# A change to a kernel

A Trainium2 kernel in raw Bass. Each change is traced through the code before it is run; then its result is given, and at the end why.

## The inputs

From the reference program:

~~~python
kernel_name = 'mk_flamingo_gated_d2_seqx_r8_3d45a7'
~~~

The reference program's inputs, by name, type and shape:

~~~text
x: float32 [8, 128, 512]
ctx_4096: float32 [8, 128, 512]
mask_1x1xSxS2_ff0: float32 [1, 1, 128, 128]
g_xattn: float32 [2]
g_ffn: float32 [2]
L0_ffn_W_base: float32 [512, 512]
L0_ffn_b_base: float32 [512]
L0_ffn_W_gate: float32 [8, 512]
L0_ffn_A: float32 [8, 16, 512]
L0_ffn_B: float32 [8, 512, 16]
L1_xattn_Wq: float32 [4096, 512]
L1_xattn_Wk: float32 [1024, 512]
L1_xattn_Wv: float32 [1024, 512]
L1_xattn_Wo: float32 [512, 4096]
L1_xattn_q_norm_w: float32 [128]
L1_xattn_k_norm_w: float32 [128]
L1_ffn_lora_A: float32 [8, 16, 512]
L1_ffn_lora_B: float32 [8, 512, 16]
L1_ffn_W: float32 [512, 512]
L1_ffn_bias: float32 [512]
L1_ffn_lora_weights: float32 [8]
~~~

## The kernel

This version passes the check below. Parts that the changes do not touch are left out, as marked.

~~~python
from contextlib import ExitStack
import concourse.bass as bass
from concourse import mybir
F32 = mybir.dt.float32
F32R = mybir.dt.float32r
ALU = mybir.AluOpType
ACT = mybir.ActivationFunctionType
AX = mybir.AxisListType
P = 128
B = 8
D = 512
CH = D // P
G = 8
HG = 4
E = 8
R = 16
ER = E * R
TOPK = 9
BL = P // 32
NEG = -(2.0 ** 127)
LN_EPS = 1e-5
RMS_EPS = 1e-5
(K_FWD, V_RE, V_IM, W_RE, W_IM, C_INV1, C_INV2, O_INV1, O_INV2, IDENT) = range(10)
N_DFT = 10
def need(eng, sem, value, hold=False):
    if isinstance(value, int) and value <= 0:
        return
    eng.wait_ge(sem, value)
    if hold and not isinstance(value, int):
        eng.nop(nofuse=True)
def cols(start, n):
    return slice(start, start + n) if isinstance(start, int) else bass.ds(start, n)
def flamingo_kernel(nc, x, ctx_n, ctx_t, mask, gates, dft_d, wbase_d, wag_d, bb_d, bcat_d,
                    wq_d, wkv_d, wo_d, qn_d, kn_d, lA_d, lB_d, lw_d, w1_d, b1_d, out):
    N = G * B
    RING = 4
    WKV_AT, WO_AT = 0, 3
    WQ_AT = {1: (0,), 2: (1,), 4: (2,), 5: (3,)}
    FIRST_WQ_AT = {4: (0, 1), 5: (2, 3)}
    FOLD = N - B
    STAT, BIAS, TURN, FEED = N - B + 4, N - B + 5, N - B + 5, N - B + 6
    with ExitStack() as top:
        def sem(name):
            return top.enter_context(nc.semaphore(name))
        def sb(name, shape, dt=F32):
            return top.enter_context(nc.sbuf_tensor(name, shape, dt))
        pair = [top.enter_context(nc.psum_tensor(f"pair{i}", [P, 1024], F32)) for i in range(4)]
        bank = [pair[i // 2][:, i % 2 * 512:(i % 2 + 1) * 512] for i in range(8)]
        with ExitStack() as first:
            def early(name, shape):
                return first.enter_context(nc.sbuf_tensor(name, shape, F32))
# ... lines 52 to 115 left out
        with ExitStack() as routing:
            wag = routing.enter_context(nc.sbuf_tensor("wag", [P, CH, ER + E], F32))
# ... lines 118 to 148 left out
        def turned_rows(b):
            return n2T[:] if b < B - 1 else dft[:, W_IM:W_IM + CH, :].rearrange("p m t -> p (m t)")
        def q_spectrum(b):
            return base_bank if b == 1 else corr_bank
        def n2_bank(b):
            return wi_bank if b < B - 1 else route_bank
        s_bank = bank[0].rearrange("p (i t) -> p i t", i=BL)
        o_bank, y_bank = bank[6], bank[7]
        def buf(n):
            return 1 + (n % 2 if n >= 3 else 0)
        def last_in_buf(n):
            return n if n < 3 else (0 if n == 3 else n - 1)
        def q_bank(n):
            return bank[2 * buf(n)]
        def kv_bank(n):
            return pair[buf(n)][:, HG * P:(HG + 2) * P]
        def qk_bank(n):
            return pair[buf(n)][:, 0:(HG + 1) * P].rearrange("p (h t) -> p h t", h=HG + 1)
        def v_bank(n):
            return pair[buf(n)][:, (HG + 1) * P:(HG + 2) * P]
        def queries(n, i):
            return qkT[n % 2][:, i, 0:HG, :].rearrange("p h y -> p (h y)")
        qk_dram = [nc.dram_tensor(f"qk_scratch{i}", (BL, P // BL, BL, (HG + 1) * P // BL), F32, kind="Internal").ap()
                   for i in range(2)]
        p_dram = [nc.dram_tensor(f"p_scratch{i}", (BL, P // BL, BL, HG * P // BL), F32, kind="Internal").ap()
# ... lines 174 to 176 left out
        CUTS = (0, 1, 3, B)
# ... lines 178 to 225 left out
        g_hi = sem("a_g_high")
        g_lo = sem("a_g_low")
        ct_hi = sem("a_ctx_turned_high")
        ct_lo = sem("a_ctx_turned_low")
        ld_wq = [sem(f"c_wq_loaded{c}") for c in range(CH)]
        ld_wo = [sem(f"c_wo_loaded{h}") for h in range(HG)]
        ld_wkv = sem("c_wkv_loaded")
        ld_mask = sem("c_mask_loaded")
        ld_norm = [sem("c_q_norm_loaded"), sem("c_k_norm_loaded")]
        wq_h = sem("c_wq_high")
        wq_l = sem("c_wq_low")
        wkv_h = sem("c_wkv_high")
        wkv_l = sem("c_wkv_low")
        wqk_done = sem("c_wqk")
        wo_h = sem("c_wo_high")
        wo_l = sem("c_wo_low")
        s_done = sem("c_scores")
        qkv_done = sem("c_qkv")
        qk_turned = sem("c_qk_blocks_turned")
        p_turned = sem("c_prob_blocks_turned")
        qk_out = [sem(f"c_qk_blocks_written{i}") for i in range(2)]
        p_out = [sem(f"c_prob_blocks_written{i}") for i in range(2)]
        qk_in = [sem(f"c_qk_exchanged{i}") for i in range(2)]
        p_in = [sem(f"c_probs_exchanged{i}") for i in range(2)]
        o_done = sem("c_o")
        y_done = sem("c_y")
        o_h = sem("c_o_high")
        p_h = sem("c_p_high")
        exped = sem("c_exp")
        qk_sq = sem("c_qk_squared")
        k_h = sem("c_keys_scaled")
        v_h = sem("c_v_high")
        y_add = sem("c_y_added")
        masked = sem("c_scores_masked")
        maxed = sem("c_max")
        p_l = sem("c_p_low")
        o_l = sem("c_o_low")
        recip = sem("c_sum_reciprocal")
        qk_ss = sem("c_qk_squares_summed")
        v_l = sem("c_v_low")
        qk_nat = sem("c_qk_normed")
        normed = sem("c_probs_normed")
        qk_eps = sem("c_qk_eps")
        qk_root = sem("c_qk_root")
        ld_d = [sem(f"d_loaded{i}") for i in range(5)]
        coefd = sem("d_coef")
        folded = sem("d_folded")
        we_sum = sem("d_weight_sum")
        we_h = sem("d_weight_high")
        we_l = sem("d_weight_low")
        d_stats = sem("d_stats")
        d_root = sem("d_root")
        d_norm = sem("d_norm")
        d_bias = sem("d_bias")
        turned = sem("d_turned")
        t_h = sem("d_turned_high")
        t_l = sem("d_turned_low")
        mm = sem("d_product")
        ysum = sem("d_y")
        stored = [sem("d_stored0"), sem("d_stored1")]
        PICK = 4
        WARM = 10
        ROUTE = 6
        H = P // 2
        def xb(b):
            return xres[:, b * D:(b + 1) * D]
        def has(b):
            return 0 <= b < B
        def on(n):
            return 0 <= n < N
        def batch(n, first):
            return n - first if 0 <= n - first < B else None
        def chunk(n, first):
            return n - first if 0 <= n - first < CH else None
        def at(n):
            return slice(n % B * P, (n % B + 1) * P)
        def slots(slot):
            for n in range(1, FEED + B + 1):
                slot(n)
        def wkv_at(n):
            return on(n) and on(n + B) and n == (3 if n < B else n // B * B + WKV_AT)
        def wq_at(n):
            if not on(n) or not on(n + B):
                return ()
            return (FIRST_WQ_AT if n < B else WQ_AT).get(n % B, ())
        def landed(n):
            return 16 * (n // 2 + 1)
        with nc.Block() as block:
            @block.sync
            def _(sp):
                def load_batches(i):
                    a, z = CUTS[i], CUTS[i + 1]
                    sp.dma_start(xres[:, a * D:z * D].rearrange("p (b d) -> p b d", d=D),
                                 x[a:z].rearrange("b p d -> p b d")).then_inc(ld_x[i], 16)
                def load_ctx(b):
                    need(sp, k_fwd, 3 * (b - 1))
                    sp.dma_start(ctxn[:, b % 2, :], ctx_n[b]).then_inc(ld_c[b % 2], 16)
                def load_turned_ctx(b):
                    need(sp, ct_lo, b)
                    sp.dma_start(ctxt[:].rearrange("p c t -> p (c t)"), ctx_t[b]).then_inc(ld_ct, 16)
                load_batches(0)
                sp.dma_start(dft[:, 0:V_IM + 1, :], dft_d[:, 0:V_IM + 1, :]).then_inc(ld_dft[0], 16)
                load_ctx(0)
                sp.dma_start(dft[:, V_IM + 1:N_DFT, :], dft_d[:, V_IM + 1:N_DFT, :]).then_inc(ld_dft[1], 16)
                load_batches(1)
                load_ctx(1)
                sp.dma_start(gates_in[:], gates[:]).then_inc(ld_g, 16)
                load_turned_ctx(0)
                sp.dma_start(wag[:], wag_d[:]).then_inc(ld_w[1], 16)
                sp.dma_start(wbase[:], wbase_d[:]).then_inc(ld_w[0], 16)
                sp.dma_start(bb[:], bb_d[:]).then_inc(ld_w[3], 16)
                sp.dma_start(bcat[:], bcat_d[:]).then_inc(ld_w[2], 16)
                load_ctx(2)
                load_batches(2)
                load_ctx(3)
                load_turned_ctx(1)
                sp.dma_start(wkv_raw[:], wkv_d[0]).then_inc(ld_wkv, 16)
                for c in range(CH):
                    sp.dma_start(wq_raw[:, c, :], wq_d[c]).then_inc(ld_wq[c], 16)
                sp.dma_start(norm_w[:, 0:1], qn_d[:]).then_inc(ld_norm[0], 16)
                sp.dma_start(norm_w[:, 1:2], kn_d[:]).then_inc(ld_norm[1], 16)
                for b in range(3, B):
                    if b > 3:
                        load_ctx(b)
                    load_turned_ctx(b - 1)
                load_turned_ctx(B - 1)
                sp.wait_ge(corr, B)
                for h in range(HG):
                    sp.dma_start(wo_raw[:, h, :], wo_d[h]).then_inc(ld_wo[h], 16)
                def load_wkv(g):
                    sp.wait_ge(wkv_l, 2 * g)
                    sp.dma_start(wkv_raw[:], wkv_d[g]).then_inc(ld_wkv, 16)
                def load_wq(g, c):
                    sp.wait_ge(wq_l, CH * (g - 1) + c + 1)
                    sp.dma_start(wq_raw[:, c, :], wq_d[CH * g + c]).then_inc(ld_wq[c], 16)
                def load_wo(g, h):
                    sp.wait_ge(wo_l, HG * (g - 1) + h + 1)
                    sp.dma_start(wo_raw[:, h, :], wo_d[HG * g + h]).then_inc(ld_wo[h], 16)
                def write_blocks(n, tile, dram, turned, read, done):
                    sp.wait_ge(turned, n + 1)
                    if n >= 2:
                        sp.wait_ge(read[n % 2], landed(n - 2))
                    q = P // BL
                    for i in range(BL):
                        sp.dma_start(dram[n % 2][:, :, i, :].rearrange("j z r -> z j r"),
                                     tile[i * q:(i + 1) * q, :].rearrange("z (j r) -> z j r", j=BL)).then_inc(
                                         done[n % 2], 16)
                def write_qk(n):
                    write_blocks(n, qk_blocks, qk_dram, qk_turned, qk_in, qk_out)
                def write_probs(n):
                    write_blocks(n, p_blocks, p_dram, p_turned, p_in, p_out)
                def read_qk(n):
                    sp.wait_ge(qk_out[n % 2], BL * landed(n))
                    need(sp, s_done, n - 1)
                    sp.dma_start(qkT[n % 2][:].rearrange("p i h y -> p (i h y)"),
                                 qk_dram[n % 2].rearrange("j z i r -> (j z) (i r)")).then_inc(qk_in[n % 2], 16)
                def read_probs(n):
                    sp.wait_ge(p_out[n % 2], BL * landed(n))
                    need(sp, p_h, n)
                    need(sp, p_l, n)
                    sp.dma_start(pTf[:], p_dram[n % 2].rearrange("j z h r -> (j z) (h r)")).then_inc(p_in[n % 2], 16)
                load_wkv(1)
                for c in range(CH):
                    load_wq(1, c)
                sp.wait_ge(w_fwd, 2 * B)
                sp.dma_start(maskt, mask[:]).then_inc(ld_mask, 16)
                for n in range(-1, N + 1):
                    g, b = n // B, n % B
                    if on(n + 1):
                        write_qk(n + 1)
                    if on(n - 1):
                        write_probs(n - 1)
                    if on(n + 1):
                        read_qk(n + 1)
                    if on(n - 1):
                        read_probs(n - 1)
                    if n > 0 and g + 2 < G:
                        if wkv_at(n - 1):
                            load_wkv(g + 2)
                        for c in wq_at(n - 1):
                            load_wq(g + 2, c)
                    if n > 0 and g + 1 < G and b == WO_AT + 1:
                        for h in range(HG):
                            load_wo(g + 1, h)
                    if n == (G - 2) * B + WKV_AT + 1:
                        sp.dma_start(lw[:], lw_d[:]).then_inc(ld_d[2], 16)
                        sp.wait_ge(wkv_l, 2 * G)
                        sp.dma_start(lA, lA_d[:]).then_inc(ld_d[0], 16)
                        sp.dma_start(lBc, lB_d[:]).then_inc(ld_d[1], 16)
                    if n == (G - 2) * B + 6:
                        sp.wait_ge(wq_l, CH * G)
                        sp.dma_start(w1[:], w1_d[:]).then_inc(ld_d[3], 16)
                    if n == (G - 1) * B + WO_AT + 1:
                        sp.wait_ge(wo_l, HG * G)
                        sp.dma_start(bg, b1_d[:]).then_inc(ld_d[4], 16)
                for b in range(B):
                    sp.wait_ge(ysum, b + 1)
                    if b >= 2:
                        sp.wait_ge(stored[b % 2], 16 * (b // 2))
                    sp.dma_start(out[b], y[b % 2]).then_inc(stored[b % 2], 16)
                for i in range(2):
                    sp.wait_ge(stored[i], 16 * B // 2)
            @block.gpsimd
            def _(pool):
                pool.memset(prod1[:, 0:P], 0.0).then_inc(zeros, 1)
                pool.memset(neghalf[:], -0.5).then_inc(consts, 1)
                pool.memset(ninth[:], NEG).then_inc(consts, 1)
                pool.memset(lg[:], NEG).then_inc(consts, 1)
                pool.memset(two[:], NEG).then_inc(consts, 1)
                pool.wait_ge(consts, 4)
                def scale_and_shift(stats, root, norm, mv, sc, n):
                    pool.wait_ge(stats, 2 * n + 2)
                    pool.tensor_scalar(mv[:, 1:2], mv[:, 1:2], LN_EPS, None, ALU.add).then_inc(root, 1)
                    pool.wait_ge(root, 3 * n + 1)
                    need(pool, norm, n)
                    pool.tensor_tensor(sc[:, 0:1], mv[:, 1:2], neghalf[:, 0:1], ALU.pow).then_inc(root, 1)
                    pool.wait_ge(root, 3 * n + 2)
                    pool.tensor_scalar(sc[:, 1:2], mv[:, 0:1], sc[:, 0:1], -1.0, ALU.mult,
                                       ALU.mult).then_inc(root, 1)
                def f_scale(b):
                    scale_and_shift(f_stats, f_root, f_norm, f_mv, f_sc, b)
                def h_scale(b):
                    scale_and_shift(h_stats, h_root, h_norm, h_mv, h_sc, b)
                def g_scale(b):
                    scale_and_shift(g_stats, g_root, g_norm, g_mv, g_sc, b)
                def low_turned_ctx(b):
                    here = slice(b * P, (b + 1) * P)
                    pool.wait_ge(ct_hi, b + 1)
                    pool.tensor_tensor(cT_lo[:, :, here], ctxt[:], cT_hi[:, :, here].bitcast(F32),
                                       ALU.subtract).then_inc(ct_lo, 1)
                def low_rows(b):
                    here = slice(b * P, (b + 1) * P)
                    pool.wait_ge(g_hi, b + 1)
                    pool.tensor_tensor(nT_lo[:, :, here], turned_rows(b).rearrange("p (c t) -> p c t", c=CH),
                                       nT_hi[:, :, here].bitcast(F32), ALU.subtract).then_inc(g_lo, 1)
                def add_bias(b):
                    if b == 0:
                        pool.wait_ge(bias_gated, 1)
                    pool.wait_ge(h_norm, b + 1)
                    pool.tensor_tensor(xb(b), xb(b), bb[:], ALU.add).then_inc(h_bias, 1)
                def lag_weights(b):
                    pool.wait_ge(picked, PICK * b + 4)
                    pool.tensor_tensor(wlagn[:], wlag[:], wrec[:].unsqueeze(2).broadcast_to([P, CH, P]),
                                       ALU.mult).then_inc(w_norm, 1)
                def sums(b):
                    pool.wait_ge(o_prod, 4 * b + 2)
                    pool.tensor_tensor(op[0][:], op[0][:], op[1][:], ALU.add).then_inc(o_sum, 1)
                    pool.wait_ge(o_prod, 4 * b + 4)
                    pool.tensor_tensor(op[2][:], op[2][:], op[3][:], ALU.subtract).then_inc(o_sum, 1)
                def low_wkv(g, halves=(0, 1)):
                    pool.wait_ge(wkv_h, g + 1)
                    for i in halves:
                        w = slice(i * D, (i + 1) * D)
                        pool.tensor_tensor(wkv_lo[g % 2][:, w], wkv_raw[:, w], wkv_hi[g % 2][:, w].bitcast(F32),
                                           ALU.subtract).then_inc(wkv_l, 1)
                def low_wq(g, c):
                    k = g % 2 * CH + c
                    pool.wait_ge(wq_h, CH * g + c + 1)
                    if g == 1 and c == 0:
                        pool.wait_ge(w_fwd, 2 * B)
                        pool.wait_ge(h_out, B)
                        pool.wait_ge(h_bias, B)
                    pool.tensor_tensor(wq_lo[k], wq_raw[:, c, :], wq_hi[k].bitcast(F32),
                                       ALU.subtract).then_inc(wq_l, 1)
                def low_wo(g, h):
                    pool.wait_ge(wo_h, HG * g + h + 1)
                    if g == 0 and h == 0:
                        pool.wait_ge(w_norm, B)
                        pool.wait_ge(h_out, B)
                    pool.tensor_tensor(wo_lo[:, h, :], wo_raw[:, h, :], wo_hi[:, h, :].bitcast(F32),
                                       ALU.subtract).then_inc(wo_l, 1)
                def norm_probs(n):
                    need(pool, recip, n + 1)
                    pool.tensor_tensor(prob[:], prob[:], erec[:].unsqueeze(2).broadcast_to([P, BL, P]),
                                       ALU.mult).then_inc(normed, 1)
                def inverse_norms(n):
                    need(pool, qk_ss, n + 1)
                    pool.tensor_scalar(qkse[:], qkss[:], P * RMS_EPS, None, ALU.add).then_inc(qk_eps, 1)
                    need(pool, qk_eps, n + 1)
                    need(pool, qk_nat, n)
                    pool.tensor_tensor(qkr[:], qkse[:], neghalf[:, 0:HG + 1], ALU.pow).then_inc(qk_root, 1)
                def a_slot(b):
                    if b == 3:
                        low_wkv(0)
                    if b in (4, 5):
                        for c in (2 * b - 8, 2 * b - 7):
                            low_wq(0, c)
                    if b > 0:
                        low_turned_ctx(b)
                    lag_weights(b)
                    if b == 0:
                        f_scale(2)
                        low_turned_ctx(0)
                    if has(b - 2):
                        add_bias(b - 2)
                    if has(b - 1):
                        h_scale(b - 1)
                    if has(b - 3):
                        low_rows(b - 3)
                    if has(b - 2):
                        g_scale(b - 2)
                    sums(b)
                    if b > 0 and has(b + 2):
                        f_scale(b + 2)
                def slot(n):
                    g = n // B
                    if on(n - 1):
                        norm_probs(n - 1)
                    b = batch(n, STAT)
                    if b is not None:
                        k = b % 2
                        pool.wait_ge(d_stats, 2 * b + 2)
                        pool.tensor_scalar(d_mv[:, k, 1:2], d_mv[:, k, 1:2], LN_EPS, None,
                                           ALU.add).then_inc(d_root, 1)
                        pool.wait_ge(d_root, 2 * b + 1)
                        pool.tensor_tensor(d_rstd[:, k:k + 1], d_mv[:, k, 1:2], neghalf[:, 0:1],
                                           ALU.pow).then_inc(d_root, 1)
                    if n == 1:
                        low_wo(0, 0)
                    if n == 2:
                        g_scale(B - 1)
                        low_wo(0, 2)
                    if n == 3:
                        low_rows(B - 1)
                    if n >= B and wkv_at(n):
                        low_wkv(g + 1)
                    for c in wq_at(n):
                        low_wq(g + 1, c)
                    if on(n) and n > B and n % B == WO_AT:
                        for h in range(HG):
                            low_wo(g, h)
                    if on(n + 2):
                        inverse_norms(n + 2)
                    if n == 1:
                        low_wo(0, 1)
                    if n == 2:
                        low_wo(0, 3)
                    if n < B and wkv_at(n):
                        low_wkv(g + 1)
                    c = chunk(n, FOLD + 2)
                    if c is not None:
                        pool.wait_ge(we_h, c + 1)
                        pool.tensor_tensor(we_lo[:, c, :], w1[:, c, :], we_hi[:, c, :].bitcast(F32),
# ... lines 569 to 596 left out
            def _(act):
                def normalise(dst, b, sc, root, done):
                    act.wait_ge(root, 3 * b + 3)
                    act.activation(dst, xb(b), ACT.Identity, bias=sc[:, 1:2], scale=sc[:, 0:1]).then_inc(done, 1)
                def high_turned_ctx(b):
                    act.wait_ge(ld_ct, 16 * b + 16)
                    act.activation(cT_hi[:, :, b * P:(b + 1) * P], ctxt[:], ACT.Copy).then_inc(ct_hi, 1)
                def copy_spectrum(b):
                    need(act, c_prod, 2 * b)
                    act.wait_ge(k_fwd, 3 * b + 1)
                    act.activation(kfa[:, 0, :], k_banks[0], ACT.Copy).then_inc(k_copied, 1)
                def copy_swapped(b):
                    act.activation(kfa[0:H, 1, :], k_banks[0][H:P, :], ACT.Copy).then_inc(k_copied, 1)
                    act.activation(kfa[H:P, 1, :], k_banks[0][0:H, :], ACT.Copy).then_inc(k_copied, 1)
                def copy_quarter(b, i):
                    need(act, o_prod, 4 * (b - 1))
                    act.wait_ge(k_fwd, 3 * b + 2 + i)
                    act.activation(kfb[:, b % 2 * 2 + i, :], k_banks[1 - i], ACT.Copy).then_inc(k_copied, 1)
                def lag_exponents(b):
                    act.wait_ge(picked, PICK * b + 1)
                    act.activation(ntop[:], top8[:, :, 0], ACT.Copy, scale=-1.0).then_inc(top_neg, 1)
                    act.wait_ge(top_neg, b + 1)
                    act.wait_ge(picked, PICK * b + 2)
                    for j in range(CH):
                        act.activation(corr_bank[:, j * P:(j + 1) * P], corr_bank[:, j * P:(j + 1) * P], ACT.Exp,
                                       bias=ntop[:, j:j + 1]).then_inc(e_lag, 1)
                def copy_lags(b):
                    act.wait_ge(w_trans, b + 1)
                    act.activation(wT[:], wi_bank, ACT.Copy).then_inc(w_copied, 1)
                def copy_rows(b):
                    act.wait_ge(h_trans, b + 1)
                    act.activation(n1T[:].rearrange("p c t -> p (c t)"), h_bank, ACT.Copy).then_inc(h_copied, 1)
                def route_exponents(b):
                    act.wait_ge(h_step, ROUTE * b + 2)
                    act.activation(two[:, 0:2], lg8[:, 0:2], ACT.Copy).then_inc(h_exp, 1)
                    act.activation(nlg[:], lg8[:, 0:1], ACT.Copy, scale=-1.0).then_inc(h_exp, 1)
                    act.wait_ge(h_exp, 3 * b + 2)
                    act.activation(eg, lg[:, 0:E], ACT.Exp, bias=nlg[:]).then_inc(h_exp, 1)
                def copy_hw(b):
                    act.wait_ge(hw_trans, b + 1)
                    act.activation(hwT[:], h_bank[:, 0:P], ACT.Copy).then_inc(hw_copied, 1)
                def high_rows(b):
                    act.wait_ge(g_trans, b + 1)
                    need(act, g_lo, b)
                    act.activation(turned_rows(b), n2_bank(b), ACT.Copy).then_inc(g_copied, 1)
                    act.wait_ge(g_copied, b + 1)
                    act.activation(nT_hi[:, :, b * P:(b + 1) * P], turned_rows(b).rearrange("p (c t) -> p c t", c=CH),
                                   ACT.Copy).then_inc(g_hi, 1)
                def high_wkv(g):
                    act.wait_ge(ld_wkv, 16 * g + 16)
                    need(act, qkv_done, B * (g - 1))
                    if g == 1:
                        act.wait_ge(f_out, B)
                    act.activation(wkv_hi[g % 2][:], wkv_raw[:], ACT.Copy).then_inc(wkv_h, 1)
                def high_wq(g, c):
                    act.wait_ge(ld_wq[c], 16 * g + 16)
                    need(act, qkv_done, B * (g - 1))
                    if g == 1 and c == 0:
                        act.wait_ge(h_out, B)
                    act.activation(wq_hi[g % 2 * CH + c], wq_raw[:, c, :], ACT.Copy).then_inc(wq_h, 1)
                def high_wo(g, h):
                    act.wait_ge(ld_wo[h], 16 * g + 16)
                    need(act, y_done, B * g)
                    if g == 0 and h == 0:
                        act.wait_ge(o_prod, 4 * B)
                    act.activation(wo_hi[:, h, :], wo_raw[:, h, :], ACT.Copy).then_inc(wo_h, 1)
                def high_out(n):
                    need(act, o_done, n + 1)
                    need(act, y_done, n)
                    act.activation(oT_hi[:], o_bank, ACT.Copy).then_inc(o_h, 1)
                def high_probs(n):
                    act.wait_ge(p_in[n % 2], landed(n))
                    need(act, o_done, n)
                    act.activation(pT_hi[:], pTf[:], ACT.Copy).then_inc(p_h, 1)
                def exponents(n):
                    need(act, maxed, n + 1)
                    need(act, p_turned, n)
                    for i in range(BL):
                        t = act.activation(prob[:, i, :], score[:, i, :], ACT.Exp, bias=nmax[:, i:i + 1],
                                           accum_out=esum[:, i:i + 1])
                    t.then_inc(exped, 1)
                def squares(n):
                    need(act, qkv_done, n + 1)
                    need(act, qk_ss, n)
                    act.activation(qksq[:], qk_bank(n), ACT.Square).then_inc(qk_sq, 1)
                def scale_keys(n):
                    act.wait_ge(qk_in[n % 2], landed(n))
                    need(act, s_done, n)
                    act.activation(kT[:].rearrange("p (i y) -> p i y", i=BL), qkT[n % 2][:, :, HG, :], ACT.Copy,
                                   scale=wqk[:]).then_inc(k_h, 1)
                def high_v(n):
                    need(act, qkv_done, n + 1)
                    need(act, o_done, n - 3)
                    if n >= 3:
                        act.wait_ge(qk_nat, n + 1)
                    act.activation(v_hi[:, n % RING, :], v_bank(n), ACT.Copy).then_inc(v_h, 1)
                def high_batch(b):
                    act.wait_ge(turned, b + 1)
                    act.activation(tT_hi[:, :, b * P:(b + 1) * P], t_bank.rearrange("p (c t) -> p c t", c=CH),
                                   ACT.Copy).then_inc(t_h, 1)
# ... lines 697 to 735 left out
                def slot(n):
                    g, b, c = n // B, n % B, chunk(n, FOLD + 2)
                    if on(n - 3):
                        high_out(n - 3)
                    if on(n) and n > B and b == WO_AT:
                        for h in range(HG):
                            high_wo(g, h)
                    if on(n) and n < N - 2:
                        scale_keys(n)
                    if n == 2:
# ... lines 746 to 749 left out
                    if on(n - 2):
                        high_probs(n - 2)
                    if n > 2 and on(n + 1):
                        high_v(n + 1)
                    if wkv_at(n):
# ... lines 755 to 757 left out
                    if c is not None:
                        act.wait_ge(we_sum, c + 1)
                        act.wait_ge(qkv_done, N - 4)
                        act.activation(we_hi[:, c, :], w1[:, c, :], ACT.Copy).then_inc(we_h, 1)
                    if on(n + 2) and n != 2:
                        squares(n + 2)
                    if n == 1:
                        for h in range(HG):
                            high_wo(0, h)
                    if n == 2:
                        normalise(n2[:], B - 1, g_sc, g_root, g_norm)
                    if on(n + 1) and n >= N - 3:
                        scale_keys(n + 1)
                    if on(n):
# ... lines 772 to 814 left out
            def _(pe):
                def three_pass(out, l_hi, l_lo, r_hi, r_lo, start, stop):
                    pe.matmul(out, l_hi, r_hi, start=start, stop=False)
                    pe.matmul(out, l_hi, r_lo, start=False, stop=False)
                    return pe.matmul(out, l_lo, r_hi, start=False, stop=stop)
                def q_transform(b):
                    pe.wait_ge(f_norm, b + 1)
                    if b >= 2:
                        pe.wait_ge(picked, PICK * b - 1)
                    pe.matmul(q_spectrum(b), dft[:, K_FWD, :], nx[:], start=True, stop=True).then_inc(q_fwd, 1)
                def ctx_transform(b, i):
                    if i == 0:
                        pe.wait_ge(ld_c[b % 2], 16 * (b // 2) + 16)
                    need(pe, k_copied, (5 * b, 5 * b - 1, 5 * b + 3)[i])
                    pe.matmul(k_banks[i % 2], dft[:, K_FWD + i, :], ctxn[:, b % 2, :], start=True,
                              stop=True).then_inc(k_fwd, 1)
                def correlation(b):
                    pe.wait_ge(c_prod, 2 * b + 2)
                    if b == 1:
                        pe.wait_ge(picked, PICK * b - 1)
                    for j in range(CH):
                        w = slice(j * P, (j + 1) * P)
                        pe.matmul(corr_bank[:, w], prod1[:, w], dft[:, C_INV1, :], start=True, stop=False)
                        t = pe.matmul(corr_bank[:, w], prod2[:, w], dft[:, C_INV2, :], start=False, stop=True)
                    t.then_inc(corr, 1)
                def turn_hw(b):
                    pe.wait_ge(h_step, ROUTE * (b + 1))
                    pe.wait_ge(h_copied, b + 1)
                    pe.transpose(h_bank[:, 0:P], hw[:], dft[:, IDENT, :]).then_inc(hw_trans, 1)
                def inverse(b):
                    pe.wait_ge(o_sum, 2 * b + 2)
                    pe.matmul(wr_bank, dft[:, O_INV1, :], op[0][:], start=True, stop=False)
                    pe.matmul(wr_bank, dft[:, O_INV2, :], op[2][:], start=False, stop=True).then_inc(f_out, 1)
                def base_products(b, chunks=range(CH)):
                    need(pe, h_added, b)
                    for c in chunks:
                        pe.matmul(base_bank, n1T[:, c, :], wbase[:, c, :], start=(c == 0), stop=False)
                def routed_product(b):
                    pe.wait_ge(hw_copied, b + 1)
                    pe.matmul(base_bank, hwT[:], bcat[:], start=False, stop=True).then_inc(h_out, 1)
                def turn_lags(b):
                    pe.wait_ge(w_norm, b + 1)
                    need(pe, g_copied, b - 2)
                    need(pe, o_prod, 4 * b)
                    for j in range(CH):
                        t = pe.transpose(wi_bank[:, j * P:(j + 1) * P], wlagn[:, j, :], dft[:, IDENT, :])
                    t.then_inc(w_trans, 1)
                def lag_transforms(b):
                    pe.wait_ge(w_copied, b + 1)
                    need(pe, f_added, b)
                    pe.matmul(wr_bank, dft[:, W_RE, :], wT[:], start=True, stop=True).then_inc(w_fwd, 1)
                    pe.matmul(wi_bank, dft[:, W_IM, :], wT[:], start=True, stop=True).then_inc(w_fwd, 1)
                def turn_rows(b):
                    pe.wait_ge(h_norm, b + 1)
                    need(pe, hw_copied, b)
                    for c in range(CH):
                        t = pe.transpose(h_bank[:, c * P:(c + 1) * P], n1[:, c * P:(c + 1) * P], dft[:, IDENT, :])
                    t.then_inc(h_trans, 1)
# ... lines 873 to 939 left out
                def project_qkv(n):
                    project_q(n, range(CH))
                    project_kv(n).then_inc(qkv_done, 1)
# ... lines 943 to 955 left out
                def probs_v(n):
                    need(pe, p_h, n + 1)
                    need(pe, p_l, n + 1)
                    need(pe, o_h, n)
                    need(pe, o_l, n)
                    if n == 0:
                        pe.wait_ge(h_added, B)
                    three_pass(o_bank, v_hi[:, n % RING, :], v_lo[:, n % RING, :],
                               pT_hi[:], pT_lo[:], True, True).then_inc(o_done, 1)
                def fold(c, n):
                    if c == 0:
                        pe.wait_ge(ld_d[0], 16)
                        pe.wait_ge(coefd, 2)
                    need(pe, we_sum, c)
                    pe.matmul(fold_bank, lA[:, c * P:(c + 1) * P], lBc, start=True, stop=True).then_inc(folded, 1)
# ... lines 971 to 995 left out
                def a_slot(b):
# ... lines 997 to 1014 left out
                    if b == B - 2:
                        project_kv(0)
                    if b >= 2 and has(b + 2):
                        ctx_transform(b + 2, 0)
                    if has(b - 1):
# ... lines 1020 to 1099 left out
            def _(dve):
                def statistics(b, stat, mv, done, root):
                    spread(b, stat, done)
                    moments(b, stat, mv, done, root)
                def spread(b, stat, done):
                    need(dve, done, 2 * b)
                    dve.bn_stats(stat[:], xb(b)).then_inc(done, 1)
                def moments(b, stat, mv, done, root):
                    dve.wait_ge(done, 2 * b + 1)
                    need(dve, root, 3 * b)
                    dve.bn_aggr(mv[:], stat[:]).then_inc(done, 1)
                def f_first(b):
                    spread(b, f_stat, f_stats)
                def f_last(b):
                    moments(b, f_stat, f_mv, f_stats, f_root)
                def f_statistics(b):
                    if b == CUTS[2]:
                        dve.wait_ge(ld_x[2], 16)
                    f_first(b)
                    f_last(b)
                def corr_product(b, i):
                    if i == 0:
                        dve.wait_ge(q_fwd, b + 1)
                        dve.wait_ge(k_copied, 5 * b + 3)
                    dve.tensor_tensor((prod1, prod2)[i][:], q_spectrum(b), kfa[:, i, :], ALU.mult).then_inc(c_prod, 1)
# ... lines 1125 to 1136 left out
                    for j in range(CH):
                        t = dve.match_replace(rest9[:, j, :], ninth[:, j, :], rest8[:, j, :], NEG)
                    t.then_inc(lag9, 1)
                    dve.wait_ge(lag9, 2 * b + 2)
                    dve.wait_ge(e_lag, CH * b + CH)
                    need(dve, w_norm, b)
                    for j in range(CH):
                        t = dve.scalar_tensor_tensor(wlag[:, j, :], rest9[:, j, :], NEG,
                                                     corr_bank[:, j * P:(j + 1) * P],
                                                     ALU.is_equal, ALU.mult, accum_out=wsum[:, j:j + 1])
                    t.then_inc(picked, 1)
                    dve.wait_ge(picked, PICK * b + 3)
                    dve.reciprocal(wrec[:], wsum[:]).then_inc(picked, 1)
                def add_lagged(b):
                    dve.wait_ge(f_out, b + 1)
                    dve.scalar_tensor_tensor(xb(b), wr_bank, gate[:, 0:1], xb(b), ALU.mult, ALU.add).then_inc(f_added, 1)
                    dve.wait_ge(f_added, b + 1)
                    statistics(b, h_stat, h_mv, h_stats, h_root)
                def add_routed(b):
                    dve.wait_ge(h_out, b + 1)
                    dve.wait_ge(h_bias, b + 1)
                    dve.scalar_tensor_tensor(xb(b), base_bank, gate[:, 1:2], xb(b), ALU.mult, ALU.add).then_inc(h_added, 1)
                    dve.wait_ge(h_added, b + 1)
                    statistics(b, g_stat, g_mv, g_stats, g_root)
                def out_products(b):
                    k = b % 2 * 2
                    dve.wait_ge(k_copied, 5 * b + 5)
                    need(dve, f_out, b)
                    dve.wait_ge(w_fwd, 2 * b + 1)
                    dve.tensor_tensor(op[0][:], wr_bank, kfb[:, k, :], ALU.mult).then_inc(o_prod, 1)
                    dve.wait_ge(w_fwd, 2 * b + 2)
                    dve.tensor_tensor(op[1][:], wi_bank, kfb[:, k + 1, :], ALU.mult).then_inc(o_prod, 1)
                    dve.tensor_tensor(op[2][:], wr_bank, kfb[:, k + 1, :], ALU.mult).then_inc(o_prod, 1)
                    dve.tensor_tensor(op[3][:], wi_bank, kfb[:, k, :], ALU.mult).then_inc(o_prod, 1)
                def route_first(b):
                    n = ROUTE * b
                    dve.wait_ge(h_low, b + 1)
                    dve.tensor_copy(lg[:, 0:E], route_bank[:, ER:ER + E]).then_inc(h_step, 1)
                    dve.wait_ge(h_step, n + 1)
                    dve.max(lg8[:], lg[:, 0:E]).then_inc(h_step, 1)
                def route_last(b):
                    n = ROUTE * b
                    dve.wait_ge(h_exp, 3 * b + 1)
                    dve.match_replace(lgr[:], two[:], lg[:], NEG).then_inc(h_step, 1)
                    dve.wait_ge(h_step, n + 3)
                    dve.wait_ge(h_exp, 3 * b + 3)
                    dve.scalar_tensor_tensor(rw[:], lgr[:, 0:E], NEG, eg, ALU.is_equal, ALU.mult,
                                             accum_out=rsum[:]).then_inc(h_step, 1)
                    dve.wait_ge(h_step, n + 4)
                    dve.reciprocal(rrec[:], rsum[:]).then_inc(h_step, 1)
                    dve.wait_ge(h_step, n + 5)
                    dve.scalar_tensor_tensor(hw[:].rearrange("p (e r) -> p e r", e=E),
                                             route_bank[:, 0:ER].rearrange("p (e r) -> p e r", e=E), rrec[:],
                                             rw[:].unsqueeze(2).broadcast_to([P, E, R]), ALU.mult,
                                             ALU.mult).then_inc(h_step, 1)
                def route(b):
                    route_first(b)
                    route_last(b)
                def add_out(n):
                    b = n % B
                    need(dve, y_done, n + 1)
                    need(dve, y_add, n)
                    dve.scalar_tensor_tensor(xb(b), y_bank, gate[:, 2:3], xb(b),
                                             ALU.mult, ALU.add).then_inc(y_add, 1)
                    if batch(n + 4, STAT) is not None:
                        k = b % 2
                        dve.wait_ge(y_add, n + 1)
                        if b >= 2:
                            dve.wait_ge(d_norm, b - 1)
                        dve.bn_stats(d_stat[:, k, :], xb(b)).then_inc(d_stats, 1)
                        dve.wait_ge(d_stats, 2 * b + 1)
                        dve.bn_aggr(d_mv[:, k, :], d_stat[:, k, :]).then_inc(d_stats, 1)
                def mask_and_max(n):
                    need(dve, s_done, n + 1)
                    need(dve, exped, n)
                    dve.tensor_tensor(score[:], s_bank, maskt,
                                      ALU.add).then_inc(masked, 1)
                    need(dve, masked, n + 1)
                    dve.tensor_reduce(nmax[:], score[:], AX.X, ALU.max, negate=True).then_inc(maxed, 1)
                def low_probs(n):
                    need(dve, p_h, n + 1)
                    dve.tensor_tensor(pT_lo[:], pTf[:], pT_hi[:].bitcast(F32), ALU.subtract).then_inc(p_l, 1)
                def turn_probs(n):
                    need(dve, normed, n + 1)
                    if n > 0:
                        dve.wait_ge(p_out[(n - 1) % 2], BL * landed(n - 1))
                    dve.transpose(p_blocks[:].rearrange("p (j i y) -> p i j y", j=BL, i=BL),
                                  prob[:].rearrange("p i (j z) -> p i j z", j=BL)).then_inc(p_turned, 1)
                def low_out(n):
                    need(dve, o_h, n + 1)
                    dve.tensor_tensor(oT_lo[:], o_bank, oT_hi[:].bitcast(F32), ALU.subtract).then_inc(o_l, 1)
                def reciprocals(n):
                    need(dve, exped, n + 1)
                    need(dve, normed, n)
                    dve.reciprocal(erec[:], esum[:]).then_inc(recip, 1)
                def sum_squares(n):
                    need(dve, qk_sq, n + 1)
                    need(dve, qk_eps, n)
                    dve.tensor_reduce(qkss[:], qksq[:], AX.X, ALU.add).then_inc(qk_ss, 1)
                def low_v(n):
                    need(dve, v_h, n + 1)
                    dve.tensor_tensor(v_lo[:, n % RING, :], v_bank(n), v_hi[:, n % RING, :].bitcast(F32),
                                      ALU.subtract).then_inc(v_l, 1)
                def scale_qk(n):
                    need(dve, qk_root, n + 1)
                    need(dve, qk_turned, n)
                    dve.tensor_tensor(qkn[:], qk_bank(n), qkr[:].unsqueeze(2).broadcast_to([P, HG + 1, P]),
                                      ALU.mult).then_inc(qk_nat, 1)
                def turn_qk(n):
                    need(dve, qk_nat, n + 1)
                    if n > 0:
                        dve.wait_ge(qk_out[(n - 1) % 2], BL * landed(n - 1))
                    dve.transpose(qk_blocks[:].rearrange("p (j h y) -> p h j y", j=BL, h=HG + 1),
                                  qkn[:].rearrange("p h (j z) -> p h j z", j=BL)).then_inc(qk_turned, 1)
                def add_batch(b):
                    dve.wait_ge(mm, b + 1)
                    dve.wait_ge(d_bias, b + 1)
                    if b >= 2:
                        dve.wait_ge(stored[b % 2], 16 * (b // 2))
                    dve.scalar_tensor_tensor(y[b % 2], f_banks[b % 2], gate[:, 3:4], xb(b),
                                             ALU.mult, ALU.add).then_inc(ysum, 1)
                def low_batch(b):
                    dve.wait_ge(t_h, b + 1)
                    dve.tensor_tensor(tT_lo[:, :, b * P:(b + 1) * P], t_bank.rearrange("p (c t) -> p c t", c=CH),
                                      tT_hi[:, :, b * P:(b + 1) * P].bitcast(F32), ALU.subtract).then_inc(t_l, 1)
                def norm_batch(b):
                    k = b % 2
                    if b == 0:
                        dve.wait_ge(wo_l, HG * G)
                    dve.wait_ge(d_root, 2 * b + 2)
                    if b >= 3:
                        dve.wait_ge(turned, b - 2)
                    dve.tensor_scalar(n3[b % 3], xb(b), d_mv[:, k, 0:1], d_rstd[:, k:k + 1],
                                      ALU.subtract, ALU.mult).then_inc(d_norm, 1)
                def constants():
                    dve.wait_ge(ld_dft[1], 16)
                    dve.tensor_copy(ident[:], dft[:, IDENT, :]).then_inc(ident_done, 1)
                    dve.wait_ge(tanhed, 1)
                    dve.wait_ge(ld_w[3], 16)
                    dve.tensor_scalar(bb[:], bb[:], gate[:, 1:2], None, ALU.mult).then_inc(bias_gated, 1)
                def a_slot(b):
                    pick_lags(b)
                    if b == 0:
                        corr_product(1, 0)
                        corr_product(1, 1)
                        constants()
                    if has(b - 1):
                        add_lagged(b - 1)
                    if b > 0:
                        corr_product(b + 1, 0)
                        corr_product(b + 1, 1)
                    if has(b - 2):
                        add_routed(b - 2)
                    if b < 2:
                        f_statistics(b + 2)
                    out_products(b)
                    if b >= 2 and has(b + 2):
                        f_first(b + 2)
                    if has(b - 1):
                        route_first(b - 1)
                    if b >= 2 and has(b + 2):
                        f_last(b + 2)
                    if has(b - 1):
                        route_last(b - 1)
                def slot(n):
                    c = chunk(n, FOLD)
                    if on(n - 1):
                        reciprocals(n - 1)
                    if n == 2:
                        sum_squares(4)
                    if on(n - 4):
                        add_out(n - 4)
                    if on(n - 3):
                        low_out(n - 3)
                    if on(n - 1):
                        turn_probs(n - 1)
                    if n >= 2 and on(n + 1):
                        low_v(n + 1)
                    if on(n - 2):
                        low_probs(n - 2)
                    if c is not None:
                        dve.wait_ge(ld_d[3], 16)
                        dve.wait_ge(folded, c + 1)
                        dve.tensor_tensor(w1[:, c, :], fold_bank, w1[:, c, :], ALU.add).then_inc(we_sum, 1)
                    if on(n + 2) and n != 2:
                        sum_squares(n + 2)
                    if on(n):
                        mask_and_max(n)
                    if on(n + 2):
                        scale_qk(n + 2)
                        turn_qk(n + 2)
                    if n == 1:
                        add_routed(B - 1)
                    if n == FOLD - 1:
                        dve.wait_ge(ld_d[1], 16)
                        dve.wait_ge(ld_d[2], 16)
                        dve.tensor_scalar(coef[:], lw[:], 2.0, None, ALU.mult).then_inc(coefd, 1)
                        dve.wait_ge(coefd, 1)
                        dve.tensor_scalar(lBc, lBc, coef[:], None, ALU.mult).then_inc(coefd, 1)
                    if batch(n, FEED + 1) is not None:
                        add_batch(batch(n, FEED + 1))
                    if n == BIAS:
                        dve.wait_ge(ld_d[4], 16)
                        dve.tensor_scalar(bg, bg, gate[:, 3:4], None, ALU.mult).then_inc(coefd, 1)
                    if batch(n, STAT) is not None:
                        norm_batch(batch(n, STAT))
                    if batch(n, TURN) is not None:
                        low_batch(batch(n, TURN))
                dve.wait_ge(ld_x[0], 16)
                f_statistics(0)
                corr_product(0, 0)
                corr_product(0, 1)
                dve.wait_ge(ld_x[1], 16)
                f_statistics(1)
                for b in range(B - 1):
                    a_slot(b)
                pick_lags(7)
                add_lagged(6)
                add_routed(5)
                dve.wait_ge(ld_norm[0], 16)
                dve.wait_ge(ld_norm[1], 16)
                dve.tensor_scalar(wqk[:], norm_w[:, 0:1], float(P) ** 0.5, None, ALU.mult).then_inc(wqk_done, 1)
                out_products(7)
                dve.wait_ge(wqk_done, 1)
                dve.tensor_scalar(wqk[:], wqk[:], norm_w[:, 1:2], None, ALU.mult).then_inc(wqk_done, 1)
                sum_squares(0)
                low_v(0)
                route(6)
                scale_qk(0)
                turn_qk(0)
                add_lagged(7)
                add_routed(6)
                sum_squares(1)
                low_v(1)
                route_first(7)
                scale_qk(1)
                route_last(7)
                turn_qk(1)
                sum_squares(2)
                dve.wait_ge(ld_mask, 16)
                mask_and_max(0)
                low_v(2)
                scale_qk(2)
                turn_qk(2)
                slots(slot)
def dft_constants():
    import numpy as np
    t = np.arange(P)
    f = np.concatenate([np.arange(0, P // 2 + 1), np.arange(1, P // 2)])
    is_im = (np.arange(P) > P // 2)[:, None]
    ph = 2 * np.pi * np.outer(f, t) / P
    fwd = np.where(is_im, -np.sin(ph), np.cos(ph))
    weight = np.where((f == 0) | (f == P // 2), 1.0, 2.0)[:, None]
    inv1 = weight * np.cos(ph) / P
    inv2 = np.where(is_im, -1, 1) * weight * np.sin(ph) / P
    theta = 2 * np.pi * (4 * np.arange(P) + 1) / (4 * P)
    w = np.exp(-1j * np.outer(theta, t))
    v = w.copy()
    v[:, P - 1] += np.exp(-1j * np.outer(theta, np.arange(P, 2 * P))).sum(1)
    m = [fwd.T, v.real.T, v.imag.T, w.real.T, w.imag.T, inv1, inv2, w.real / P, w.imag / P, np.eye(P)]
    return np.ascontiguousarray(np.stack(m, axis=1).astype(np.float32))
def kernel(**inputs):
    import numpy as np
    import concourse.bacc as bacc
    from concourse.bass_utils import run_bass_kernel_spmd
    a = {k: np.asarray(v) for k, v in inputs.items()}
    def chunked(w):
        return w.reshape(w.shape[0], CH, P).transpose(2, 1, 0)
    wk = a["L1_xattn_Wk"].reshape(G, P, CH, P).transpose(0, 3, 2, 1)
    wv = a["L1_xattn_Wv"].reshape(G, P, CH, P).transpose(0, 3, 2, 1)
    laid = {
        "x": a["x"],
        "ctx_n": a["ctx_4096"],
        "ctx_t": a["ctx_4096"].reshape(B, P, CH, P).transpose(0, 3, 2, 1).reshape(B, P, D),
        "mask": np.broadcast_to(a["mask_1x1xSxS2_ff0"].reshape(1, BL, P // BL, P),
                                (HG, BL, P // BL, P)).transpose(0, 2, 1, 3).reshape(P, BL, P),
        "gates": np.broadcast_to(np.stack([a["g_xattn"][0], a["g_ffn"][0], a["g_xattn"][1], a["g_ffn"][1]]), (P, 4)),
        "dft": dft_constants(),
        "wbase": chunked(a["L0_ffn_W_base"]),
        "wag": np.concatenate([chunked(a["L0_ffn_A"].reshape(ER, D)), chunked(a["L0_ffn_W_gate"])], axis=2),
        "bb": np.broadcast_to(a["L0_ffn_b_base"], (P, D)),
        "bcat": a["L0_ffn_B"].transpose(0, 2, 1).reshape(ER, D),
        "wq": a["L1_xattn_Wq"].reshape(G, HG * P, CH, P).transpose(0, 2, 3, 1).reshape(G * CH, P, HG * P),
        "wkv": np.concatenate([wk, wv], axis=3).reshape(G, P, CH * 2 * P),
        "wo": a["L1_xattn_Wo"].reshape(D, G * HG, P).transpose(1, 2, 0),
        "qn": a["L1_xattn_q_norm_w"].reshape(P, 1),
        "kn": a["L1_xattn_k_norm_w"].reshape(P, 1),
        "lA": a["L1_ffn_lora_A"].reshape(P, D),
        "lB": a["L1_ffn_lora_B"].transpose(0, 2, 1).reshape(P, D),
        "lw": np.repeat(a["L1_ffn_lora_weights"], R).reshape(P, 1),
        "w1": chunked(a["L1_ffn_W"]),
        "b1": np.broadcast_to(a["L1_ffn_bias"], (P, D)),
    }
    nc = bacc.Bacc("TRN2", target_bir_lowering=False, num_devices=1)
    arrays, args = {}, []
    for name, v in laid.items():
        v = np.ascontiguousarray(v)
        arrays[f"in_{name}"] = v
        args.append(nc.dram_tensor(f"in_{name}", v.shape, mybir.dt.from_np(v.dtype), kind="ExternalInput").ap())
    args.append(nc.dram_tensor("out_0", (B, P, D), F32, kind="ExternalOutput").ap())
    names = list(laid)
    by = dict(zip(names, args))
    flamingo_kernel(nc, by["x"], by["ctx_n"], by["ctx_t"], by["mask"], by["gates"], by["dft"], by["wbase"],
                    by["wag"], by["bb"], by["bcat"], by["wq"], by["wkv"], by["wo"], by["qn"], by["kn"],
                    by["lA"], by["lB"], by["lw"], by["w1"], by["b1"], args[-1])
    r = run_bass_kernel_spmd(nc, [arrays], core_ids=[0])
    return r.results[0]["out_0"]
~~~

## The check

Each version is built for the chip and then run in the instruction-level simulator with its race detector on. The run must end, and the outputs must be finite and agree with the reference within bounds. A version can fail by a data race, a semaphore race, a deadlock, NaN or inf, wrong values, a read of memory that it has not written, or a refusal by the build. The simulator fills memory that was never written with NaN and refuses most reads of bytes that still belong to an earlier tile. The race detector takes semaphore waits and drains, with what follows from them, as order. Queue order serves between TensorE's matmuls and transposes, except in the row-tile case below; on another engine it does not order a compute instruction's write after an earlier compute instruction's read, whatever the distance. It also counts as data races, when nothing orders them, two engines on one PSUM bank and 32-partition quadrant, reads included; two matmuls from different row tiles of one tiling mode into one bank and quadrant; and two Pool instructions in which different Q7 cores both read or both write the same 16 partitions, the cores being counted from each operand's start partition. A wait on an engine's compute instruction covers its earlier compute instructions. Most reads of SBUF or PSUM bytes last written under another tensor's name are refused, padding included.

## Change 1, to the kernel above

~~~diff
--- before.py
+++ after.py
@@ -393,9 +393,11 @@
                     g, b = n // B, n % B
                     if on(n + 1):
                         write_qk(n + 1)
+                    if on(n + 1) and n == 2:
+                        read_qk(n + 1)
                     if on(n - 1):
                         write_probs(n - 1)
-                    if on(n + 1):
+                    if on(n + 1) and n != 2:
                         read_qk(n + 1)
                     if on(n - 1):
                         read_probs(n - 1)
@@ -1304,6 +1306,7 @@
                         reciprocals(n - 1)
                     if n == 2:
                         sum_squares(4)
+                        low_probs(0)
                     if on(n - 4):
                         add_out(n - 4)
                     if on(n - 3):
@@ -1312,7 +1315,7 @@
                         turn_probs(n - 1)
                     if n >= 2 and on(n + 1):
                         low_v(n + 1)
-                    if on(n - 2):
+                    if n > 2:
                         low_probs(n - 2)
                     if c is not None:
                         dve.wait_ge(ld_d[3], 16)
~~~

### Trace

1. The diff, hunk by hunk.
 - SP loop, `n == 2`: `read_qk(3)` moves from after `write_probs(1)` to before it. It touches `qk_dram[1]`, `qkT[1]`, `qk_out[1]`, `qk_in[1]` and `s_done`.
 - DVE `slot`, `n == 2`: `low_probs(0)` is called right after `sum_squares(4)`. It touches `pTf`, `pT_hi`, `pT_lo`, `p_h` and `p_l`.
 - DVE `slot`: the guard of `low_probs(n - 2)` changes from `on(n - 2)` to `n > 2`.

2. SP at n = 2. The new order is `write_qk(3)`, `read_qk(3)`, `write_probs(1)`, `read_probs(1)`. `read_qk(3)` waits for `qk_out[1] >= 4 * landed(3)` = 4 * 32 = 128. Four DMAs of `write_qk(1)` give 64 and four of `write_qk(3)` give 64, and both are issued earlier. It also waits for `s_done >= 2`.
 Can this now hold back something it depends on? `write_qk(3)` needs `qk_turned >= 4`, from `turn_qk(3)` in DVE slot 1. In that slot `mask_and_max(1)` stands before `turn_qk(3)` and has already waited for `s_done >= 2`. So neither wait needs `write_probs(1)`, whose `p_turned >= 2` comes from DVE slot 2. This closes with no cycle.

3. Overwrite of `qkT[1]`. The earlier content was for n = 1. The wait `need(sp, s_done, n - 1)` travels inside `read_qk`, so the DMA still waits for the scores of 1. `qk_in[1]` goes from 16 to 32. `write_blocks(3)` has already waited for `read[1] >= landed(1)` = 16 before the second increment. The body of `scores` is left out, but the move leaves these waits unchanged.

4. `low_probs(0)` in DVE slot 2. It waits for `p_h >= 1`, from `high_probs(0)` in ACT slot 2, which waits for `p_in[0] >= 16`. That is `read_probs(0)` in SP iteration 1, which needs `p_out[0] >= 64` and hence `turn_probs(0)` in DVE slot 1. None of it needs `turn_probs(1)` or `low_v(3)`, which the call now precedes.
 Could ACT be stuck ahead of `high_probs(0)`? `scale_keys(2)` needs `qk_in[0] >= 32` and `s_done >= 2`, both reachable. ACT lines 746 to 749 are left out and cannot be judged; nothing printed there needs the later part of DVE slot 2.

5. Data of the moved call. `pTf` is next overwritten by `read_probs(1)`, which has `need(sp, p_l, n)` = 1. `pT_hi` is read after the wait on `p_h`. All operands are SBUF operands of the same kind as before. The allocation lines of `pT_lo` are left out, so any reuse of earlier bytes cannot be checked here. The count of `p_l` after slot 2 is 1, as before.

6. The new guard at the low end. For n = 1 there is no call, as before. For n = 2 the guard is false and the explicit call supplies `low_probs(0)`, so nothing is doubled. For n = 3 it calls `low_probs(1)`, the same as the old form. A middle trip, n = 30, calls `low_probs(28)` and waits for `p_h >= 29`, also as before.

7. Does the guard still stop at the high end? N = G * B = 64, and FEED = N - B + 6 = 62. `slots` runs `for n in range(1, FEED + B + 1)`, which is n = 1 to 70. The old `on(n - 2)` was true up to n = 65. The new guard stays true for n = 66 to 70, which adds `low_probs(64)` to `low_probs(68)`.

8. Trip n = 66 on DVE. `on(62)` gives `add_out(62)`, `on(63)` gives `low_out(63)`, then comes `low_probs(64)`. Its first line is `need(dve, p_h, n + 1)`, a `wait_ge(p_h, 65)`; the value is a positive int, so `need` does not skip it.

9. Who raises `p_h`? The printed increment is in `high_probs`, called in ACT `slot` under `if on(n - 2)`, hence for 0 to 63: 64 increments. A hidden call `high_probs(64)` would itself need `p_in[0] >= landed(64)` = 528. SP calls `read_probs(n - 1)` only under `on(n - 1)`, with 32 even probs, so `p_in[0]` ends at 512. Thus `p_h` stays at 64 and the wait for 65 is never met.

10. Consequence. DVE stops in slot 66, before the remaining `add_batch` and `norm_batch` calls, such as `add_batch(3)` at n = 66 (FEED + 1 = 63). `ysum` stops at 3, so SP waits at `sp.wait_ge(ysum, b + 1)` for b = 3 for ever. The extra subtraction never runs, so no race or wrong value comes from it.

11. Weighing. The SP reorder and the early `low_probs(0)` close on printed waits, apart from the left-out ACT and allocation lines. The lost upper bound is certain on every schedule: DVE should wait for a 65th `p_h` increment that nothing can supply. The forecast is a hang.

Verdict before the run: it deadlocks (chance of passing: 2 in 100).

### Result

The version deadlocked.

~~~text
DeadlockException: Deadlock detected!
simulate(): machine quiescent with 10 timeline(s) still parked — deadlock:
  Core 0: DVE is stuck at I-11364 (TensorTensor, kernel.py:1220): c_p_high (Sem194) is 64 and must be >= 65. Everything found on this core that adds to it has run; ACT I-4375 (Activation, kernel.py:672) is the last in program order.
  Core 0: PL is stuck at I-2400 (TensorScalarPtr, kernel.py:540): d_stats (Sem221) is 14 and must be >= 16. DVE I-11379 (BNStats, kernel.py:1208) would add 1, but comes 9 instructions after I-11364, where DVE is stuck; 1 more instruction would add to it.
  Core 0: SP is stuck at I-1455 (EventSemaphore, just before kernel.py:427): d_y (Sem229) is 3 and must be >= 4. DVE I-11368 (TensorScalarPtr, kernel.py:1258) would add 1, but comes 2 instructions after I-11364, where DVE is stuck; 4 more instructions would add to it.
  Core 0: PE is stuck at I-8780 (EventSemaphore, just before kernel.py:819): d_turned_low (Sem227) is 5 and must be >= 6. DVE I-11373 (TensorTensor, kernel.py:1262) would add 1, but comes 5 instructions after I-11364, where DVE is stuck; 2 more instructions would add to it.
  Core 0: ACT is stuck at I-4384 (Activation, ker
~~~

## Trying a fix

Steps 7 to 9 found this: the guard `n > 2` lost its upper bound, so `low_probs(64)` runs in slot 66. DVE I-11364 waits for `c_p_high` at 65, and it stays at 64. A repair has to restore the upper bound while leaving out n = 2.

~~~diff
--- before.py
+++ after.py
@@ -1316,5 +1316,5 @@
                     if n >= 2 and on(n + 1):
                         low_v(n + 1)
-                    if n > 2:
+                    if n > 2 and on(n - 2):
                         low_probs(n - 2)
                     if c is not None:
~~~

With `on(n - 2)` back, the calls run for n = 3 to 65, and with the explicit `low_probs(0)` they number 64, matching the 64 increments of `p_h`. DVE then reaches the remaining `add_batch` and `norm_batch` calls. The risk left is the reordered SP read and the early call: their printed waits close, and the run already got as far as slot 66 with both in place. A race in them would likely have shown first. Chance of passing: 94 in 100.

The patched version passed the check.

The pass confirms that the restored bound removes the hang; the patched version was not run on a chip. The patch cures the fault, adds no wait, and keeps both the early `low_probs(0)` and the moved `read_qk(3)`, so it gives up nothing of the change. The two moves passed together with the new guard; no run tested either alone, so neither is proven by itself.

## Why change 1 failed

The rule comes from the code and the message: a wait above the total of all increments is never met. Before the change, `on(n - 2)` kept `low_probs` to the same range as `high_probs`, which raises what it waits for. A chip run would hang too (not run); the Trainium skill's page on debugging hangs lists an unsatisfiable semaphore wait as a usual cause.

The trace in hindsight. The forecast of a hang was right, and steps 7 to 9 decided it. Step 10's stop of `ysum` at 3 matches `d_y` in the message. Steps 4 and 5 left doubts on left-out ACT lines and on the allocation of `pT_lo`. The patched version keeps the early `low_probs(0)` and the moved `read_qk(3)` and passes, so in the simulator those doubts settle in their favour. Step 9 covered a possible unseen `high_probs(64)` by showing that `p_in[0]` ends at 512, below 528; the message confirms that the increments end at 64.

To carry over. When one trip of a pipelined helper is peeled off and its guard is rewritten, check both ends of the range: here `on(n - 2)` also carried the upper bound, and the slot loop runs past the last item. Compare the highest wait value with the total number of increments.
